# A change to a kernel

A Trainium2 kernel in Tile. Each change is traced through the code before it is run; then its result is given, and at the end why.

## The inputs

From the reference program:

~~~python
kernel_name = 'mk_gnn_resnorm_d1_gnn_r8_608c05'
~~~

The reference program's inputs, by name, type and shape:

~~~text
x: float32 [6250, 256]
src: int32 [200000]
dst: int32 [200000]
L0_gnn_W_gc: float32 [256, 256]
L0_gnn_b_gc: float32 [256]
L0_gnn_W_res: float32 [256, 256]
L0_gnn_b_res: float32 [256]
L0_gnn_Wg: float32 [256, 64]
L0_gnn_bg: float32 [64]
L0_gnn_w1: float32 [64, 256, 512]
L0_gnn_b1: float32 [64, 512]
L0_gnn_w2: float32 [64, 512, 256]
L0_gnn_b2: float32 [64, 256]
L0_gnn_gamma: float32 [256]
L0_gnn_beta: float32 [256]
~~~

## The kernel

This version passes the check below. Parts that the changes do not touch are left out, as marked.

~~~python
from contextlib import ExitStack
import concourse.bass as bass
import concourse.tile as tile
from concourse import mybir
from concourse.bass import ds
from concourse.masks import make_identity
from concourse._compat import with_exitstack
F32 = mybir.dt.float32
F32R = mybir.dt.float32r
BF16 = mybir.dt.bfloat16
FP16 = mybir.dt.float16
I32 = mybir.dt.int32
# ... lines 13 to 20 left out
PSUM = bass.MemoryType.PSUM
DRAM = bass.MemoryType.DRAM
# ... lines 23 to 26 left out
N = 6250
TP = 125
NT = N // TP
D = 256
H = 512
E = 64
# ... lines 33 to 36 left out
NGR = 1568
NGU = -(-NE // 128)
WIN = 128
WIDE = WIN + 4
ACW = N + WIN
# ... lines 42 to 46 left out
NU = -(-NT // 3)
MAGIC = 12582912.0
LEAD = 6.0
MARGIN = 48
# ... lines 51 to 57 stand in the diff
MOST = -(-FIRST // 128)
HAVE = [max(r for r, s in SIZES if s > 128 * k) for k in range(1, MOST)]
ENDS = [r + sum(min(r, h) for h in HAVE) for r in HAVE]
COLS = E + sum(HAVE)
FULL = CAP // 128
# ... lines 63 to 67 left out
def _place(r):
    return r + sum(min(r, h) for h in HAVE), 1 + sum(r < h for h in HAVE), next(s for a, s in SIZES if r < a)
def _packed():
    def quarters(r):
        s = _place(r)[2]
        return -(-(s % 128) // 32) if s > 128 else 0
    ones, twos, threes = ([r for r in range(E) if quarters(r) == q] for q in (1, 2, 3))
    assert len(ones) >= len(threes)
# ... lines 76 to 78 left out
    half = len(twos) // 2
    pairs = [(a, b, 96) for a, b in zip(threes, [r for r in ones if r not in left])]
    return pairs + [(a, b, 64) for a, b in zip(twos[:half], twos[half:2 * half])]
PACKED = _packed()
# ... lines 83 to 85 left out
def _plan():
# ... lines 87 to 99 left out
    while us < (NGU - g) * 2.0:
        best = None
        for w in range(2, 12):
            for k in range(1, 12):
# ... lines 104 to 112 left out
                if best is None or c / (n * k) < best[0]:
                    best = (c / (n * k), k, w, n)
        c, k, w, n = best
        dense.append((g, k, w, n))
# ... lines 117 to 119 left out
    while g < NGU:
        k = 1
        while g + k < NGU and span(g, k + 1) <= WIN:
            k += 1
        gather.append((g, k))
# ... lines 125 to 128 left out
ND = len(DENSE)
WMAX = max(c[2] for c in DENSE)
NPM = -(-max(c[3] for c in DENSE) // 8) * 8
NC = ND + len(GATHER)
# ... lines 133 to 139 left out
ABOVE = [NT] + [-(-int(_node(c[0]) + WIN + MARGIN) // TP) for c in GATHER[:-1]]
LOW = [b * TP for b in BELOW] + [0] * len(GATHER)
HIGH = [N] * ND + [a * TP - WIN for a in ABOVE[1:]] + [N]
@with_exitstack
def gnn_moe_kernel(ctx, tc, x_in, x_turned, src, dst, bases, nexts, firsts, parts, lasts, runs, W_gc, b_gc, W_res, b_res, Wg, bg, w1, b1, w2, b2,
# ... lines 145 to 150 stand in the diff
    def node_rows(ap, t0, n):
        return ap[t0 * TP:(t0 + n) * TP, :].rearrange("(t p) d -> p t d", p=TP)
    def node_dma(eng, to_sbuf, tile_ap, rows):
        for a, b in ((0, 112), (112, TP)):
# ... lines 155 to 158 left out
    def node_load(eng, tile_ap, ap, t0, n):
        rows, d = ap.shape
        whole = n if (t0 + n - 1) * TP + 128 <= rows else n - 1
        if whole:
            at = ap[t0 * TP:t0 * TP + 128, :]
            step = at.ap[0][0]
            eng.dma_start(out=tile_ap[:, :whole, :], in_=bass.AP(at.tensor, at.offset, [[step, 128], [TP * step, whole], [1, d]]))
        if whole < n:
            node_dma(eng, True, tile_ap[:TP, whole:n, :], node_rows(ap, t0 + whole, 1))
    def bcast_rows(ap, n):
        return ap.rearrange("(o d) -> o d", o=1).to_broadcast([n, ap.shape[0]])
    def f32(ap):
        return ap.bitcast(F32)
    dram = ctx.enter_context(tc.tile_pool(name="dram", bufs=1, space=DRAM))
# ... lines 173 to 175 left out
    x_dram = dram.tile([N, D], F32, name="x_dram")
    mis_dram = dram.tile([128, NGR], F32, name="mis_dram")
    y_dram = dram.tile([2 * N + 128 * COLS, D], F32, name="y_dram")
    const = ctx.enter_context(tc.tile_pool(name="const", bufs=1))
    ident = const.tile([128, 128], F32, name="ident")
    make_identity(nc, ident)
    iota_f = const.tile([128, 128], F32, name="iota_f")
    G.iota(iota_f, pattern=[[1, 128]], base=0, channel_multiplier=0,
# ... lines 184 to 190 left out
    G.iota(pidx, pattern=[[0, 1]], base=0, channel_multiplier=1,
           allow_small_or_imprecise_dtypes=True)
# ... lines 193 to 207 left out
    with tc.using_default_side("right"):
        staying = tc.tile_pool(name="stay", bufs=1)
        stay = staying.__enter__()
    w_gc = picked.bitcast(F32)[:, :2 * D].rearrange("p (k d) -> p k d", k=2)
    with tc.tile_pool(name="edges", bufs=1) as ep, \
            tc.tile_pool(name="ps_s", bufs=1, space=PSUM) as ps_s, \
            tc.tile_pool(name="ps_g", bufs=1, space=PSUM) as ps_g, ExitStack() as later:
# ... lines 215 to 239 left out
        EARLY_P = KEPT - 2
        early_p = [ep.tile([TP, 2, 2, D], F32, name=f"p{j}", tag=f"h{j}") for j in range(EARLY_P // 2)]
        pair_of = {}
        late_p = list(range(EARLY_P, NT // 2))
# ... lines 244 to 277 left out
        with tc.tile_pool(name="left", bufs=1) as le, tc.tile_pool(name="late", bufs=1) as lp, tc.tile_pool(name="both", bufs=2) as bp, \
                tc.tile_pool(name="deg", bufs=1) as dp, tc.tile_pool(name="hot", bufs=2) as hp, \
                tc.tile_pool(name="ps_deg", bufs=1, space=PSUM) as ps_deg, \
                tc.tile_pool(name="ps_a", bufs=2, space=PSUM) as ps_a:
# ... lines 282 to 284 left out
            hi = lp.tile([128, NGR], F32, name="hi", tag="b")
# ... lines 286 to 296 left out
            first = le.tile([128, NC], F32, name="first")
# ... lines 298 to 363 left out
            fold = dp.tile([128, NT], F32, name="fold")
            half = dp.tile([128, 1], F32, name="half")
# ... lines 366 to 553 left out
        def ranked(o, tmp, pick, rk, n):
            first = V.tensor_tensor(tmp, pick, rk[:, :, None, :].to_broadcast([TP, n, 2, E]), ALU.mult).ins
# ... lines 556 to 558 left out
        def paired(ap):
            return ap.rearrange("p (c r) -> p c r", r=2)[:, :, None, :]
        def rows_of_slots(q, t0, j):
            shape = [TP, TB // 2, 128, 2]
# ... lines 563 to 588 left out
        with tc.tile_pool(name="xs", bufs=1) as xs, tc.tile_pool(name="res", bufs=1) as rsp, \
                tc.tile_pool(name="hotg", bufs=3) as hg, tc.tile_pool(name="rows", bufs=1) as rp, \
                tc.tile_pool(name="hotc", bufs=2) as hc, tc.tile_pool(name="cnt", bufs=1) as cp, \
                tc.tile_pool(name="ps_c", bufs=5, space=PSUM) as ps_c:
# ... lines 593 to 596 left out
            z_left, x_left = z_left_in[:TP], x_left_in[:TP]
            early = flat[(ND - 1) % 2]
# ... lines 599 to 604 left out
            lo_all = wp.tile([128, 3, PAIRS // 2, 128, 2], U16, name="lo")
# ... lines 606 to 622 left out
            def fetch(r, idx):
                G.indirect_dma_start(out=f32(r[:, :2 * D]), out_offset=None, in_=h_dram[:, :],
                                     in_offset=bass.IndirectOffsetOnAxis(ap=idx, axis=0))
# ... lines 626 to 672 left out
                bank = ps_c.tile([128, 512], F32, name="pc")[:TP].rearrange("p (u d) -> p u d", u=2)
# ... lines 674 to 697 left out
            def lo_of(q):
                if q < NQ:
                    lo = lo_bufs[q % 3]
# ... lines 701 to 726 left out
                        live["bank"] = ps_c.tile([128, 512], F32, name="pc")
# ... lines 728 to 748 left out
            def copied_in(c, parts):
                w, bank = DENSE[c][2], []
                for j, pc in parts:
# ... lines 752 to 756 left out
                    if c == 0 and j == 0:
                        puts_of[c].append(put_in(words[0][:, :, :w], pc).ins)
                        continue
                    if j == 0:
                        step = nc.values_load(step_i[0:1, c:c + 1], engines=(DVE_E,), min_val=0, max_val=WIN - 1,
                                              skip_runtime_bounds_check_because="clipped to the window")
                        put = put_in(words[c % 2][:, :, 1:w], pc[:, :, 1:])
                        to, had = words[c % 2][:, :, 0:1], words[(c - 1) % 2][:, :, ds(step, 1)]
                    else:
                        put = put_in(words[c % 2][:, :, 1:][:, :, ds(at, w - 1)], pc[:, :, 1:])
# ... lines 767 to 769 left out
                    bank.append((to, pc[:, :, 0:1], had))
                    puts_of[c].append(put.ins)
                to_add.append((c, bank, len(puts_of[c]), live["step"]))
            def added(c, bank, upto):
                for to, more, had in bank:
# ... lines 775 to 779 left out
                    adds_of[c].append(add)
            def multiply(c, t):
                sm, ok = banks[c % 2], okc[:, c:c + 1]
                T.matmul(sm, counts[:, t, :], hrow(t), start=(t == 0), stop=(t == NT - 1))
                if t == 1:
                    nc.sync.dma_start(out=row_sums.bitcast(I32), in_=words[c % 2][TP:TP + 1, :, :WIN])
                if t == 12:
                    V.tensor_copy(row_sums, row_sums.bitcast(I32))
                if t == (26 if c >= ND - 2 else 22):
                    live["resd"] = rsp.tile([WIN, D + 2], F32, name="resd")
                    by = banks[(c + 1) % 2][:, 2 * D - 2:]
# ... lines 791 to 797 stand in the diff
                    read_right()
                if t == 3 and c:
                    taken(c - 1)
                if (c, t) == (ND - 1, NT - 1):
                    taken(c)
            def read_right():
                whole, each = nmis[:, 0:1], nmis[:TP, 1:2]
                bank = ps_c.tile([128, 512], F32, name="pc")
                T.transpose(bank[:, :128], whole.to_broadcast([128, 128]), ident)
                T.transpose(bank[:, 128:128 + TP], each.to_broadcast([TP, 128]), ident[:TP, :TP])
# ... lines 808 to 822 left out
            def last_rows():
                pw, res = banks[ND % 2][:, :D + 2], ends_met["dense"]
                T.matmul(pw, over_last, ends_met["gather"], start=True, stop=True)
# ... lines 826 to 842 stand in the diff
                return ta, tb, [(a, b, o) for a, b, o in ((0, ta, 0), (tb, NT, ta), (ta, tb, NT - tb + ta)) if a < b]
            def left_rows():
                ta, tb, _ = left_tiles()
# ... lines 846 to 852 stand in the diff
                for t0 in range(ta, tb, 2):
                    n = min(2, tb - t0)
                    node_load(nc.sync if t0 == ta else nc.scalar, z_left_in[:, t0 - ta:t0 - ta + n, :], z_dram, t0, n)
            def early_tables():
                G.tensor_scalar(part_of[:, 1:2], pidx, float(E), None, op0=ALU.is_ge)
                G.tensor_scalar(part_of[:, 0:1], pidx, float(E), None, op0=ALU.is_lt)
                G.tensor_scalar(expert_of, part_of[:, 1:2], -float(E), pidx, op0=ALU.mult, op1=ALU.add)
                for j in range(2):
                    G.tensor_scalar(fold[:, j, :], iota_f[:, :E], expert_of, None, op0=ALU.is_equal)
                G.memset(ones_e, 1.0)
                G.memset(before[:, 0:1], 0.0)
            def early_counts(n=NT):
                bank = ps_c.tile([128, 512], F32, name="pc")
                T.matmul(bank[:, :n], fold.rearrange("p j e -> p (j e)"), count_in[:, :n], start=True, stop=True)
                V.tensor_copy(counts_e[:, :n], bank[:, :n])
                V.tensor_tensor_scan(before[:, 1:n + 1], ones_e[:, :n], counts_e[:, :n], 0.0, op0=ALU.mult, op1=ALU.add)
                bases(base_m[:, :n], before[:, :n], early_hi[:, :n], early_lo[:, :n], part_of)
# ... lines 870 to 876 stand in the diff
                    G.tensor_copy(tile_e[:, o:o + b - a], iota_f[:TP, a:b])
# ... lines 878 to 886 stand in the diff
                ta, tb, spans = left_tiles()
                for i in range(TB):
                    t = next(a + t0 + i - o for a, b, o in spans if o <= t0 + i < o + b - a)
# ... lines 890 to 915 stand in the diff
                for a, b, o in some:
                    based(ps, base_m[:, a:], a, b, o - lo, a)
                live["slots"] = lambda: slots(ps, lo, hi - lo, [(rank_in[:, :, a:b], o) for a, b, o in some], rank, carry, turn_of)
            def early_slots():
                live.pop("slots")()
            def first_units():
# ... lines 922 to 930 stand in the diff
                xr = xs.tile([128, 2, D], F32, name="xr2")[:TP]
                node_dma(nc.sync, True, z[:, :n, :], rows_z)
                node_dma(nc.sync, True, xr[:, :n, :], rows_r)
                return z, xr
            def pair_load(t0):
                z = xs.tile([128, 2, D + 2], F32, name="z")
                xr = xs.tile([128, 2, D], F32, name="xr2")
                node_load(nc.sync, z, z_dram, t0, 2)
                node_load(nc.sync, xr, r_dram, t0, 2)
# ... lines 940 to 954 left out
            def x_turn(bank, xr, n):
                for u in range(n):
                    for k in range(2):
                        T.transpose(bank[:, (2 * u + k) * TP:(2 * u + k + 1) * TP], xr[:, u, k * 128:(k + 1) * 128],
                                    ident[:TP, :TP])
# ... lines 960 to 1093 left out
            def dense():
                made_of = 1
                cuts = [0, 9, NU, NU + 9, 2 * NU, 2 * NU + 8, NT]
                def both(t):
# ... lines 1098 to 1116 left out
                for c in range(1, ND):
                    g0, k, w, n = DENSE[c]
                    for j in range(n):
                        at = 1 + j * 23 // n if c == 1 else NT * (c - 2) + 24 + j * NT // n
                        for g in range(g0 + j * k, g0 + j * k + k):
                            if g % PAIRS == 0 or g == g0:
                                run = todo.setdefault(at, [])
                            run.append(g)
# ... lines 1125 to 1129 left out
                def step_us(c):
                    te, ve = (0.7 * a + 0.3 * b for a, b in zip(spent(c + 1), spent(c + 2)))
                    return max(te / 0.83, ve / (0.93 if c else 0.72)) / NT
                for c in range(ND):
                    for t in range(NT):
# ... lines 1135 to 1143 left out
                        if c == 0 and made_of <= NT + 3:
                            yield 1.4, lambda t=made_of: both(t)
# ... lines 1146 to 1152 left out
                        if c == ND - 1 and t in EARLY_STEPS:
                            yield 0.0, EARLY_STEPS[t]
                        yield step_us(c), lambda c=c, t=t: multiply(c, t)
                        if t == 32:
                            yield 0.0, lambda c=c: finished(c + 1)
# ... lines 1158 to 1170 stand in the diff
            lead = sum(us for us, _ in work[:before_rows]) + LEAD
            every = (sum(us for us, _ in work) - lead - 5.0) / len(rows)
            batch = {}
            def hot_rows(n):
# ... lines 1175 to 1178 left out
                hot = hg.tile([128, HB, WIN], F32R, name="hot")
                V.tensor_tensor(hot[:, :m, :], keyg[:, g - GD:g - GD + m, None].to_broadcast([128, m, WIN]),
                                iota_f[:, None, :].to_broadcast([128, m, WIN]), ALU.is_equal)
                for u in range(m):
                    batch[n + u] = (hot[:, u, :], n + m if u == 0 else None)
            def gather(n):
                i, g = rows[n]
                g0, k = GATHER[i]
                if g == g0:
                    live["pg"] = ps_g.tile([WIN, D + 2], F32, name="pg", padded_shape=[WIN, 512])
                hot, further = batch.pop(n)
                if further is not None:
# ... lines 1191 to 1197 left out
                if g == g0 + k - 1:
                    if not top:
                        T.matmul(live["pg"], live["overg"], ends_met["gather"], start=False, stop=True)
                    res = rsp.tile([WIN, D + 2], F32, name="resg")
# ... lines 1202 to 1211 left out
            for us, run in work:
                run()
                now += us
                while n < len(rows) and now > max(lead + n * every, held):
# ... lines 1216 to 1219 left out
            for n in range(n, len(rows)):
                gather(n)
            last_rows()
# ... lines 1223 to 1228 stand in the diff
            ge = later.enter_context(tc.tile_pool(name="gen", bufs=1))
            again = later.enter_context(tc.For_i(0, n_redo, 1))
            n_wipe = nc.values_load(wipe, min_val=0, max_val=1,
# ... lines 1232 to 1239 left out
            with tc.For_i(0, n_groups, 1) as gi:
# ... lines 1241 to 1255 left out
                pe = ps_c.tile([128, 2, 128], F32, name="pe", tag="pc", padded_shape=[128, 2, 256])
                for k in range(2):
                    T.transpose(pe[:, k, :], ends[:, k:k + 1].to_broadcast([128, 128]), ident)
# ... lines 1259 to 1272 left out
                    at = ge.tile([128, 1], F32, name="at")
# ... lines 1274 to 1310 left out
            ta, tb, spans = left_tiles()
# ... lines 1312 to 1314 left out
    xpool = ctx.enter_context(tc.tile_pool(name="xpool", bufs=1))
    x_all = xpool.tile([128, NT, D], F32, name="x")
    x = x_all[:TP]
    rpool = ctx.enter_context(tc.tile_pool(name="route", bufs=1))
    ids = rpool.tile([128, COLS], I32, name="ids")
    dest = rpool.tile([128, COLS], I32, name="dest")
# ... lines 1321 to 1332 left out
    rtp = tc.tile_pool(name="rt", bufs=1)
    rt = rtp.__enter__()
    NB = tb - ta
    NA = NT - NB
    for a, b, o in spans:
        G.tensor_copy(tile_b[:, o:o + b - a], iota_f[:TP, a:b])
    for j in range(2):
        G.tensor_scalar(digit[:, j:j + 1], pidx[:TP], 2.0, float(j + 1), op0=ALU.mult, op1=ALU.add)
    dump = rt.tile([128, COLS], F32, name="dump")
    G.iota(dump, pattern=[[128, COLS]], base=2 * N + 1, channel_multiplier=1,
           allow_small_or_imprecise_dtypes=True)
    G.tensor_copy(dump8, dump[:, :FULL])
    assert COLS <= 128
    G.tensor_copy(first_of, iota_f[:TP, :E])
    for h in HAVE:
        G.tensor_tensor(first_of[:, :h], first_of[:, :h], iota_f[:TP, :h], ALU.add)
        G.tensor_scalar(first_of[:, h:], first_of[:, h:], float(h), None, op0=ALU.add)
    lower = rt.tile([128, E], F32, name="lower")
    G.tensor_scalar(lower, iota_f[:, :E], expert_of, None, op0=ALU.is_lt)
    number = rt.tile([E, 128], F32, name="number")
    G.tensor_copy(number, pidx[:E].to_broadcast([E, 128]))
    falls = rt.tile([E, 2, len(SIZES)], F32, name="falls")
# ... lines 1355 to 1357 left out
    beside = {a: b for a, b, _ in PACKED}
    pack_of = {r: i for i, p in enumerate(PACKED) for r in p[:2]}
    alone = [[r] for r in range(E) if r not in pack_of]
    units = ([u for u in alone if _place(u[0])[1] == 1], [list(PACKED[(7 * i + 6) % len(PACKED)][:2]) for i in range(len(PACKED))],
             [u for u in alone if _place(u[0])[1] > 1])
    turns = [r for _, _, u in sorted(((i + 0.5) / len(us), k, u) for k, us in enumerate(units) for i, u in enumerate(us)) for r in u]
    assert sorted(turns) == list(range(E))
    ids_of_pack = rpool.tile([128, len(PACKED)], I32, name="ids_of_pack")
# ... lines 1366 to 1371 stand in the diff
    def with_tiles(q_t, q, t0, tiles=None):
        V.tensor_tensor(q_t, q, paired((tile_b if tiles is None else tiles)[:, t0:t0 + TB]).to_broadcast([TP, TB // 2, 128, 2]), ALU.mult)
    def blocks_of(cols, blk_b, t0, j, n):
        shape = [TP, TB // 2, n, 2]
        V.tensor_tensor(cols, paired(blk_b[:, j, t0:t0 + TB]).to_broadcast(shape),
                        iota_2[:TP, None, 1:n + 1, :].to_broadcast(shape), ALU.is_equal)
    def numbers(id_t, id_p, q_t, q_p, cols, t0, j):
        for i in range(TB):
            t = t0 + i
            edge = dict(start=(t == 0 and j == 0), stop=(t == NT - 1 and j == 1))
            T.matmul(id_t, q_t[:, i // 2, :, i % 2], cols[:, i // 2, :, i % 2], **edge)
            T.matmul(id_p, q_p[:, i // 2, :, i % 2], cols[:, i // 2, :, i % 2], **edge)
    def table(pool, id_t, id_p, blk_b, n):
        for t0, j in UNITS:
            q, q_p, q_t = (pool.tile([TP, TB // 2, 128, 2], BF16, name=name) for name in ("q", "q_p", "q_t"))
            rows_of_slots(q, t0, j)
            with_digits(q_p, q, j)
            with_tiles(q_t, q, t0)
# ... lines 1390 to 1396 stand in the diff
        idf = pool.tile([128, n], F32, name="idf")
        V.scalar_tensor_tensor(idf, id_t, float(2 * TP), idp, op0=ALU.mult, op1=ALU.add)
# ... lines 1399 to 1404 stand in the diff
        return pair
    def last_column(r):
        c, n, _ = _place(r)
        return c + n - 1
    def pack_tables(pair, bank):
        cols = [(last_column(a), last_column(b), at) for a, b, at in PACKED]
        o = 0
        while o < len(cols):
# ... lines 1413 to 1415 left out
            while da > 0 and db > 0 and o + m < len(cols) and cols[o + m] == (a + m * da, b + m * db, at):
                m += 1
            for lo, n, c, d in ((0, at, a, da), (at, 128 - at, b, db)):
                d = d if m > 1 else 1
                T.matmul(bank[lo:lo + n, :, o:o + m], ident[:n, :n], pair[:n, :, c:c + (m - 1) * d + 1:d], start=True, stop=True)
# ... lines 1421 to 1446 left out
    logit_p = ps_x.tile([TP, 8, E], F32, name="logit_p")
# ... lines 1448 to 1451 left out
    late_p = ps_x.tile([128, 512], F32, name="late_p")
    base_p = late_p[:TP, :4 * NB].rearrange("p (t k) -> p t k", k=4)
    own_p, order_p = place_p[:, :E], fold_p[:, :E]
    past_of = [p[:TP, 2 * E:2 * E + 2 * NT].rearrange("p (t j) -> p t j", j=2) for p in (place_p, late_p)]
    made_q, digits = dict(made_ahead), []
    early_ones = [tile_e, digit_e]
    def unit_rows(u):
        t0, j = u
        q = rt2.tile([TP, TB // 2, 128, 2], BF16, name="q", bufs=5)
        q_p, q_t = (rt.tile([TP, TB // 2, 128, 2], BF16, name=f"{name}{t0}_{j}") for name in ("q_p", "q_t"))
        rows_of_slots(q, t0, j)
        digits.append((q_p, q, j))
        made_q[u] = (q_t, q_p, q)
    by_columns = []
    def unit_tiles(u):
        if u in ((20, 0), (30, 1)):
            by_columns.append(u)
            return
        with_tiles(made_q[u][0], made_q[u][2], u[0], *early_ones[:1])
    unit_steps = [(run, u) for u in UNITS[EARLY_UNITS:] for run in (unit_rows, unit_tiles)]
    def unit(n):
        for _ in range(min(n, len(unit_steps))):
            run, u = unit_steps.pop(0)
            run(u)
    def digits_due(n=99):
        while digits and n:
            with_digits(*digits.pop(0), *early_ones[1:])
            n -= 1
        while by_columns and n:
            u = by_columns.pop(0)
            tiles_by_columns(made_q[u][0], made_q[u][2], u[0])
    nc.sync.dma_start(out=b1row, in_=b1)
    s_in = xt.tile([TP, HOME], F32, name="s_in", bufs=1)
    V.tensor_scalar_max(s_in[:, :NB], z_left[:, :NB, D], 1.0)
    S.activation(s_in[:, :NB], s_in[:, :NB], AF.Sqrt)
# ... lines 1487 to 1492 stand in the diff
        turn(t)
# ... lines 1494 to 1503 stand in the diff
    digits_due(1)
    logit = xt.tile([TP, NB, E], F32, name="logit", bufs=1)
    best = xt.tile([TP, NB, 8], F32, name="best", bufs=1)
    besti = xt.tile([TP, NB, 8], U32, name="besti", bufs=1)
    eb = rt.tile([TP, NB, 2], BF16, name="eb")
    pick = rt.tile([TP, NB, 2, E], BF16, name="pick")
    counts_l = rt.tile([128, NB], BF16, name="counts_l")
    turned_p = {}
    def chosen(a, n):
# ... lines 1513 to 1517 left out
        one_of(pick[:, a:a + n], eb[:, a:a + n], n)
        pt = turned_p[a] = wide_bank()[:, :n * (TP + 1)].rearrange("p (t c) -> p t c", t=n)
        for u in range(n):
# ... lines 1521 to 1530 stand in the diff
        T.matmul(rank_p[:, :NB, :], below_b, pick[:, :, j, :], start=(j == 0), stop=(j == 1))
    for a, n in pieces:
        S.copy(pick_t[:, ta + a:ta + a + n, :], turned_p[a][:, :, :TP], saturate=False)
    counts_f = rt.tile([128, NB + 1], F32, name="counts_f")
    V.tensor_copy(counts_f[:, 0:1], before[:, NT:])
    V.tensor_copy(counts_f[:, 1:], counts_p)
    before_l = rt.tile([128, NB + 1], F32, name="before_l")
# ... lines 1538 to 1543 stand in the diff
    unit(1)
    scr = rt.tile([128, E], F32, name="scr")
    more_of = rt.tile([128, 1], F32, name="more_of")
    V.scalar_tensor_tensor(scr, own_p, own, ones[:, :E], op0=ALU.is_gt, op1=ALU.mult, accum_out=more_of)
    place = rt.tile([128, 1], F32, name="place")
    V.scalar_tensor_tensor(scr, own_p, own, lower, op0=ALU.is_equal, op1=ALU.mult, accum_out=place)
    V.tensor_add(place, place, more_of)
    first_b = rt.tile([128, 1], F32, name="first_b")
    for k, h in enumerate(HAVE):
        V.scalar_tensor_tensor(first_b, place, float(h), first_b if k else place, op0=ALU.min, op1=ALU.add)
    first_m = rt.tile([128, 2], BF16, name="first_m")
    V.tensor_scalar(first_m, part_of, first_b, None, op0=ALU.mult)
    digits_due()
    SPLIT = 2 * TB
    def pasts(lo, hi):
        for a, b, o in spans:
            for t in range(a, b):
                if lo <= o + t - a < hi:
                    T.matmul(past_of[lo > 0][:, o + t - a, :], pick_t[:, t, :], first_m, start=True, stop=True)
    lack = rt.tile([TP, 2, NT], F32, name="lack")
    col = rt.tile([TP, 2, NT], F32, name="col")
    blk_b = rt.tile([TP, 2, NT], BF16, name="blk_b")
    def columns_of(lo, hi):
        l, c, p, b = (v[:, :, lo:hi] for v in (lack, col, past_of[lo > 0].rearrange("p t j -> p j t"), turn_of))
        for k, end in enumerate(ENDS):
            V.scalar_tensor_tensor(l, p, float(end), l if k else b, op0=ALU.is_ge, op1=ALU.add)
        V.scalar_tensor_tensor(c, p, 1.0, b, op0=ALU.add, op1=ALU.add)
        V.scalar_tensor_tensor(blk_b[:, :, lo:hi], l, float(MOST), c, op0=ALU.is_lt, op1=ALU.mult)
    pasts(0, SPLIT)
    bases(base_l, before_l[:, :NB], late_hi, late_lo, part_of)
    at_place = rt.tile([E, E], F32, name="at_place")
    V.tensor_scalar(at_place, iota_f[:E, :E], place[:E], None, op0=ALU.is_equal)
    T.matmul(order_p, number, at_place, start=True, stop=True)
# ... lines 1577 to 1580 left out
    id_t = wide_bank()[:, :COLS]
    id_p = wide_bank()[:, :COLS]
# ... lines 1583 to 1595 left out
    G.tensor_scalar(valid, blk, float(FULL), None, op0=ALU.is_lt)
# ... lines 1597 to 1602 left out
    with tc.using_default_side("right"):
        wtp, gxp = tc.tile_pool(name="wt", bufs=3), tc.tile_pool(name="gx", bufs=8)
        wp, gx = wtp.__enter__(), gxp.__enter__()
# ... lines 1606 to 1610 left out
    def layer_weights(at, engines=(SP_E,)):
# ... lines 1612 to 1616 left out
    def layer_bias(at, er=None):
# ... lines 1618 to 1634 left out
    for k, r in enumerate(turns[:3]):
        firsts_of.append((layer_weights(order[0:1, r:r + 1])[0],))
        if k < 2:
            seconds_of.append(second_weights(order[0:1, r:r + 1]))
    def means():
        for t in range(ta, tb):
            T.matmul(fold_p[:TP, :D], ones[:TP, :TP], x[:, t, :], start=(t == ta), stop=(t == tb - 1))
        b1_p = fold_p[:, D:].rearrange("p (k e) -> p k e", k=4)
        for k in range(4):
            T.transpose(b1_p[:, k, :], b1row[:, k * 128:(k + 1) * 128], ident[:E, :E])
        S.copy(b1T, b1_p)
        S.activation(c0, fold_p[:TP, :D], AF.Copy, scale=1.0 / ((tb - ta) * TP))
    for k, u in enumerate(UNITS[EARLY_UNITS:]):
        while (unit_tiles, u) in unit_steps:
# ... lines 1649 to 1654 left out
        if k == 0:
            S.copy(top[:, ta:tb, :], best[:, :, :2])
# ... lines 1657 to 1660 left out
    slots_of = rt.tile([E, 1], F32, name="slots_of")
    V.scalar_tensor_tensor(scr[:E, :len(SIZES)], falls[:, 0, :], place[:E], falls[:, 1, :], op0=ALU.is_gt,
                           op1=ALU.mult, accum_out=slots_of)
    over = rt.tile([E, 1], F32, name="over")
# ... lines 1665 to 1676 stand in the diff
    rt2p.__exit__(None, None, None)
    xtp.__exit__(None, None, None)
    xwp.__exit__(None, None, None)
# ... lines 1680 to 1685 left out
    with tc.tile_pool(name="ex", bufs=2) as xp, \
            tc.tile_pool(name="ps_t", bufs=1, space=PSUM) as ps_t, \
            tc.tile_pool(name="ps_h", bufs=4, space=PSUM) as ps_h, \
            tc.tile_pool(name="ps_y", bufs=2, space=PSUM) as ps_y:
        written = []
        def free_of_last(w):
            written.append(w)
            if len(written) > AHEAD:
                for u in written[-AHEAD:-1]:
                    tc.declare_no_dep(w, u, reason="different rows of y_dram")
                tc.add_manual_dep(w, written[-AHEAD - 1].name, SYNCED, reason="the fourth write before")
        def kept(really):
            def start(**kw):
# ... lines 1699 to 1707 stand in the diff
                xgs.append(xg)
            return xgs
        guest_rows = {}
        def turned_in(xgs, ns, m, r=None):
            pt = ps_t.tile([128, 2, 512], F32, name="pte")
            for k, (xg, n) in enumerate(zip(xgs, ns)):
                for kk in range(2):
                    T.transpose(pt[:, kk, k * 128:k * 128 + n], xg[:n, kk * 128:(kk + 1) * 128], ident[:n, :n])
            if r in guest_rows:
                xgT, m = guest_rows.pop(r), m // 128 * 128
# ... lines 1718 to 1720 left out
            if r in beside:
                g, at = beside[r], PACKED[pack_of[r]][2]
                to = guest_rows[g] = xp.tile([128, 2, FIRST], F32, name="xgT", bufs=3)
                k, n = divmod(_place(g)[2], 128)
# ... lines 1725 to 1727 left out
        def first_layer(w1s, b1_e, xgT, m, paired=False):
            hT = xp.tile([128, 4, FIRST], F32, name="hT")
            apart = m % 128 if paired else 0
            end = None
            if paired:
                end = ends[made_of[0] % 4]
                if made_of[0] < 4:
                    S.activation(end, iota_f[:, None, :96].to_broadcast([128, 4, 96]), AF.Copy, scale=0.0)
# ... lines 1736 to 1758 left out
            py = ps_y.tile([128, D], F32, name="py")
# ... lines 1760 to 1765 left out
        def second_layer(w2s, b2s, hT, to, m, static):
            def block(k):
                n = min(128, m - k * 128)
                py = ps_y.tile([128, D], F32, name="py")
# ... lines 1770 to 1772 left out
                write_rows(py, [(0, n, b2s)], to[k], n, k == 0 and static, static)
            return [lambda k=k: block(k) for k in range(len(to))]
        def expert(at, idc, to, m):
            w1s, b1_e = first_weights(at)
            w2s, b2s = second_weights(at)
            hT, pieces = first_layer(w1s, b1_e, turned_in(rows_in(idc, [m], False), [m], m), m)
            for run in pieces + second_layer(w2s, b2s, hT[0], to, m, False):
                run()
        def columns(tab, e):
            c, n, m = _place(turns[e])
            return [tab[:, c + k:c + k + 1] for k in range(n)]
        slots_of_turn = [_place(r)[2] for r in turns]
        def blocks_in(e):
            r, m = turns[e], slots_of_turn[e]
            at = columns(ids, e)
            ns = [min(128, m - k * 128) for k in range(len(at))]
            if r in beside:
                at[-1], ns[-1] = ids_of_pack[:, pack_of[r]:pack_of[r] + 1], 128
            elif r in pack_of:
# ... lines 1792 to 1798 stand in the diff
        def slotted():
            rows = [fetched(e) for e in range(EARLY)]
            xgTs = [columned(rows[0], 0)]
            for e in range(-1, E):
                if e >= 0:
                    ahead(e)
                if 0 <= e < E - EARLY:
                    rows.append(fetched(e + EARLY))
                first, second = [], []
                if e + 1 < E:
                    paired = turns[e + 1] in pack_of
                    hT, first = first_layer(*firsts_of[e + 1], xgTs[e + 1], slots_of_turn[e + 1], paired)
                    hTs.append(hT)
                if e >= 0:
                    to = columns(dest, e)
                    second = second_layer(*seconds_of[e], hTs[e][0], to[:-1] if turns[e] in pack_of else to, slots_of_turn[e], True)
                    if turns[e] in beside.values():
                        second.append(lambda e=e: side_by_side(e - 1, e))
                for run in first[:2]:
                    run()
                if e + 2 < E:
                    xgTs.append(columned(rows[e + 2], e + 2))
                if e == 1:
# ... lines 1822 to 1825 left out
                    for a, b, o in spans:
# ... lines 1827 to 1830 left out
                for k in range(4):
                    for run in second[k:k + 1] + first[2 + k:3 + k]:
# ... lines 1833 to 1836 left out
                    G.tensor_tensor(fb[:, t0:t0 + n, :], fb[:, t0:t0 + n, :],
                                    bet[:, None, :].to_broadcast([TP, n, D]), ALU.add)
        def ahead(e):
# ... lines 1840 to 1845 stand in the diff
                if n > 0:
                    node_load(nc.sync, fb_all[:, t0:t0 + n, :], x_in, t0, n)
            if e + 2 < E:
                seconds_of.append(second_weights(order[0:1, turns[e + 2]:turns[e + 2] + 1]))
            if e + 3 < E:
                firsts_of.append(first_weights(order[0:1, turns[e + 3]:turns[e + 3] + 1]))
        with tc.manual_schedule(engines={PE_E, ACT_E, DVE_E, SP_E}):
            as_written.append(True)
# ... lines 1854 to 1857 left out
        with tc.For_i(0, n_left, 1), tc.tile_pool(name="all", bufs=1) as ap:
# ... lines 1859 to 1862 left out
            with tc.For_i(0, E, 1) as r:
# ... lines 1864 to 1869 left out
                id_t = ps_h.tile([128, FIRST], F32, name="id_h", tag="ph")[:, :FULL]
                id_p = ps_y.tile([128, D], F32, name="id_y", tag="py")[:, :FULL]
                table(ap, id_t, id_p, mine_b, FULL)
                ids8 = ap.tile([128, FULL], I32, name="ids8")
                dest8 = ap.tile([128, FULL], I32, name="dest8")
                tokens(ap, id_t, id_p, dump8, FULL, ids8, dest8)
                with tc.For_i(0, FULL, 1) as i:
                    idc = xp.tile([128, 1], I32, name="idc")
                    V.tensor_copy(idc, ids8[:, ds(i, 1)])
# ... lines 1879 to 1884 left out
    with tc.tile_pool(name="fin", bufs=1) as fp, tc.tile_pool(name="gat", bufs=7) as gp, \
            tc.tile_pool(name="fl", bufs=2) as fl, \
            tc.tile_pool(name="ps_m", bufs=1, space=PSUM) as ps_m, \
            tc.tile_pool(name="ps_e", bufs=1, space=PSUM) as ps_e, tc.tile_pool(name="ps_f", bufs=4, space=PSUM) as ps_f, tc.manual_schedule():
# ... lines 1889 to 1975 left out
        V.tensor_scalar(scale, scale, 0.0, BN_EPS, op0=ALU.max, op1=ALU.add)
# ... lines 1977 to 1982 left out
        def scaled(p):
            if p < LAST:
                xs = x_all[:TP + 1, 2 * p:2 * p + 2, :]
                run = (V if p < OWN else G).tensor_tensor(xs, xs, scale[:, None, :].to_broadcast([TP + 1, 2, D]), ALU.mult).ins
                if p == OWN:
                    tc.add_manual_dep(run, part["scaled"], SYNCED, reason="VectorE has its own scalings first")
# ... lines 1989 to 2044 left out
def kernel(**inputs):
# ... lines 2046 to 2052 left out
    def put(name, a):
        arrays[f"in_{name}_dram"] = a
        args.append(nc.dram_tensor(f"in_{name}_dram", a.shape, _mybir.dt.from_np(a.dtype), kind="ExternalInput").ap())
# ... lines 2056 to 2092 left out
~~~

## The check

Each version is built for the chip and then run in the instruction-level simulator with its race detector on. The run must end, and the outputs must be finite and agree with the reference within bounds. A version can fail by a data race, a semaphore race, a deadlock, NaN or inf, wrong values, a read of memory that it has not written, or a refusal by the build. The simulator fills memory that was never written with NaN and refuses most reads of bytes that still belong to an earlier tile. Tile gives a tile its slot at its first write; tiles of one tag take their slots in the order in which the code first writes them, while other ready work may be reordered; a deadlock over slots is found when the kernel is built. The race detector takes semaphore waits and drains, with what follows from them, as order. Queue order serves between TensorE's matmuls and transposes, except in the row-tile case below; on another engine it does not order a compute instruction's write after an earlier compute instruction's read, whatever the distance. It also counts as data races, when nothing orders them, two engines on one PSUM bank and 32-partition quadrant, reads included; two matmuls from different row tiles of one tiling mode into one bank and quadrant; and two Pool instructions in which different Q7 cores both read or both write the same 16 partitions, the cores being counted from each operand's start partition. A wait on an engine's compute instruction covers its earlier compute instructions. Most reads of SBUF or PSUM bytes last written under another tensor's name are refused, padding included.

## Change 1, to the kernel above

~~~diff
--- before.py
+++ after.py
@@ -51,7 +51,7 @@
 HOME = 4
 TB = 10
 EARLY_UNITS = 3
-KEPT_TAGS = (6, 9)
+KEPT_TAGS = (6, 9, 11)
 SIZES = ((1, 416), (2, 400), (3, 368), (5, 352), (7, 320), (10, 288), (12, 272), (17, 256), (21, 240), (25, 224), (31, 208),
          (34, 192), (40, 176), (45, 160), (46, 144), (50, 128), (63, 112), (64, 80))
 FIRST = max(s for r, s in SIZES)
@@ -145,6 +145,9 @@
                    gamma, beta, out):
     nc = tc.nc
     V, S, G, T = nc.vector, nc.scalar, nc.gpsimd, nc.tensor
+    def idle_products(bank, n):
+        for _ in range(n):
+            T.matmul(bank, ident[:, :bank.shape[0]], iota_f, start=True, stop=True)
     def floor_div(o, v, by):
         V.tensor_scalar(o, v, 1.0 / by, 0.5 / by - 0.5, op0=ALU.mult, op1=ALU.add)
         V.tensor_scalar(o, o, MAGIC, MAGIC, op0=ALU.add, op1=ALU.subtract)
@@ -791,7 +794,7 @@
                     T.matmul(by, row_sums, two, start=True, stop=True)
                     S.activation(live["resd"][:, D:], by, AF.Copy, scale=ok)
                     S.copy(all_sums[:, c:c + 1], by[:, 0:1])
-                if (c, t) == (ND - 1, 28):
+                if (c, t) == (ND - 1, 23):
                     V.tensor_reduce(nmis[:, 0:1], all_sums, AX.X, ALU.add)
                     V.tensor_reduce(nmis[:TP, 1:2], read_sums, AX.X, ALU.add)
                 if (c, t) == (ND - 1, 44):
@@ -826,17 +829,26 @@
                 V.tensor_tensor(res, pw, res, ALU.add)
                 sums_done(res, ND - 1)
             made = {"below": 0, "above": NT, "gathered": len(GATHER)}
-            at_early = [0]
+            at_early, tables = [0], []
             def kept(n, dt=F32):
                 n = n // 2 if dt == BF16 else n
                 o = at_early[0]
                 at_early[0] += -(-n // 8) * 8
-                return early[:, o:o + n].bitcast(dt) if dt != F32 else early[:, o:o + n]
-            part_of, expert_of, before = kept(2), kept(1), kept(NT + 1)
-            fold = kept(2 * E, BF16).rearrange("p (j e) -> p j e", j=2)
-            ones_e, counts_e, early_hi, early_lo = (kept(NT) for _ in range(4))
-            base_m = kept(4 * NT, BF16).rearrange("p (t k) -> p t k", k=4)
-            rank, carry, turn_of = (kept(2 * NT)[:TP].rearrange("p (j t) -> p j t", j=2) for _ in range(3))
+                return tables[0][:, o:o + n].bitcast(dt) if dt != F32 else tables[0][:, o:o + n]
+            part_of = expert_of = before = fold = ones_e = counts_e = early_hi = early_lo = base_m = None
+            rank = carry = turn_of = digit_e = tile_e = over_last = None
+            def early_places():
+                nonlocal part_of, expert_of, before, fold, ones_e, counts_e, early_hi, early_lo, base_m
+                nonlocal rank, carry, turn_of, digit_e, tile_e, over_last
+                tables.append(stay.tile([128, 4 * D], F32, name="tables", tag=f"h{KEPT_TAGS[0]}"))
+                part_of, expert_of, before = kept(2), kept(1), kept(NT + 1)
+                fold = kept(2 * E, BF16).rearrange("p (j e) -> p j e", j=2)
+                ones_e, counts_e, early_hi, early_lo = (kept(NT) for _ in range(4))
+                base_m = kept(4 * NT, BF16).rearrange("p (t k) -> p t k", k=4)
+                rank, carry, turn_of = (kept(2 * NT)[:TP].rearrange("p (j t) -> p j t", j=2) for _ in range(3))
+                digit_e, tile_e = kept(2)[:TP], kept(NT, BF16)[:TP]
+                over_last = kept(WIN)
+                assert at_early[0] <= 4 * D
             def left_tiles():
                 ta, tb = made["below"], made["above"]
                 assert tb - ta <= HOME
@@ -846,7 +858,7 @@
                 node_load(nc.sync, x_left_in[:, :tb - ta, :], r_dram, ta, tb - ta)
             def left_biased():
                 ta, tb, _ = left_tiles()
-                G.tensor_tensor(x_left[:, :tb - ta, :], x_left[:, :tb - ta, :],
+                V.tensor_tensor(x_left[:, :tb - ta, :], x_left[:, :tb - ta, :],
                                 bsum[:, None, :].to_broadcast([TP, tb - ta, D]), ALU.add)
             def left_loads():
                 ta, tb, _ = left_tiles()
@@ -870,7 +882,6 @@
             def none_left():
                 ta, tb, _ = left_tiles()
                 G.memset(count_in[:, ta:tb], 0.0)
-            digit_e, tile_e = kept(2)[:TP], kept(NT, BF16)[:TP]
             def early_digits():
                 ta, tb, spans = left_tiles()
                 for a, b, o in spans:
@@ -878,9 +889,8 @@
                 for j in range(2):
                     G.tensor_scalar(digit_e[:, j:j + 1], pidx[:TP], 2.0, float(j + 1), op0=ALU.mult, op1=ALU.add)
             lo_flat = lo_all.rearrange("p i c m r -> p (i c m r)").bitcast(BF16)
-            over_last = kept(WIN)
-            spaces = [[lo_flat[:TP, i * 128 * TB:(i + 1) * 128 * TB] for i in range(2)], [kept(128 * TB, BF16)[:TP] for _ in range(2)]]
-            assert at_early[0] <= NU * WIDE
+            spaces = [[lo_flat[:TP, i * 128 * TB:(i + 1) * 128 * TB] for i in range(2)], None,
+                      [early.bitcast(BF16)[:TP, i * 128 * TB:(i + 1) * 128 * TB] for i in range(2)]]
             def early_edge():
                 V.tensor_scalar(over_last, iota_f, shift[:, ND:ND + 1], None, op0=ALU.is_equal)
             def tiles_by_columns(q_t, q, t0):
@@ -890,26 +900,23 @@
                     S.activation(q_t[:, i // 2, :, i % 2], q[:, i // 2, :, i % 2], AF.Copy, scale=float(t))
             def early_unit(i):
                 t0, j = i // 2 * TB, i % 2
-                if len(spaces) <= i:
-                    spaces.append([stay.tile([128, 4 * D], F32, name=f"early{tag}", tag=f"h{tag}").bitcast(BF16)[:TP, :128 * TB]
-                                   for tag in KEPT_TAGS])
+                if spaces[i] is None:
+                    spaces[i] = [stay.tile([128, 4 * D], F32, name=f"early{tag}", tag=f"h{tag}").bitcast(BF16)[:TP, :128 * TB]
+                                 for tag in KEPT_TAGS[1:]]
                 q = hc.tile([128, PAIRS // 2, NU * WMAX, 2], BF16, name="hotk")
                 q = q.rearrange("p c m r -> p (c m r)")[:TP, :128 * TB]
                 q, q_t, q_p = (v.rearrange("p (t m r) -> p t m r", t=TB // 2, r=2) for v in (q, *spaces[i]))
                 rows_of_slots(q, t0, j)
                 S.activation(q_p, q, AF.Copy, scale=digit_e[:, j:j + 1])
                 made_ahead[t0, j] = (q_t, q_p)
-                if i:
-                    tiles_by_columns(q_t, q, t0)
+                V.tensor_tensor(q_t, q, paired(tile_e[:, t0:t0 + TB]).to_broadcast([TP, TB // 2, 128, 2]), ALU.mult)
+            def early_bases(half):
+                if half == 0:
+                    spans, lo, hi = [(0, 2 * TB, 0), None], 0, 2 * TB
                 else:
-                    live["tiles"] = lambda: V.tensor_tensor(
-                        q_t, q, paired(tile_e[:, t0:t0 + TB]).to_broadcast([TP, TB // 2, 128, 2]), ALU.mult)
-            def early_tiles():
-                live.pop("tiles")()
-            def early_bases(half):
-                ta, tb, spans = left_tiles()
-                assert ta >= 2 * TB
-                lo, hi = ((0, 2 * TB), (2 * TB, NT - tb + ta))[half]
+                    ta, tb, spans = left_tiles()
+                    assert ta >= 2 * TB
+                    lo, hi = 2 * TB, NT - tb + ta
                 ps = ps_c.tile([128, 512], F32, name="pc")[:TP, :4 * (hi - lo)].rearrange("p (t k) -> p t k", k=4)
                 some = [(max(a, a + lo - o), min(b, a + hi - o), max(o, lo)) for a, b, o in spans[:-1]]
                 some = [(a, b, o) for a, b, o in some if a < b]
@@ -922,9 +929,7 @@
                 early_counts(2 * TB)
                 early_bases(0)
                 early_slots()
-                early_unit(0)
-                early_tiles()
-                for i in range(1, EARLY_UNITS):
+                for i in range(EARLY_UNITS):
                     early_unit(i)
             def x_load(rows_z, rows_r, n):
                 z = xs.tile([128, 2, D + 2], F32, name="z")[:TP]
@@ -1158,13 +1163,16 @@
                         yield 0.0, lambda c=c: further(c)
                         if 4 <= t < (44 if c >= ND - 2 else NT):
                             yield 0.0, lambda c=c, t=t: x_step(c, t)
-            def at_22():
+            def at_2():
+                early_places()
+                early_tables()
+            def at_10():
+                left_rows()
                 none_left()
-                early_tables()
                 early_digits()
-            EARLY_STEPS = {20: left_rows, 22: at_22, 25: lambda: early_counts(2 * TB), 27: lambda: early_bases(0), 28: early_slots,
-                           29: lambda: early_unit(0), 30: early_tiles, 32: early_edge, 36: left_biased, 40: lambda: early_unit(1),
-                           43: lambda: early_unit(2), 46: early_counts}
+            EARLY_STEPS = {2: at_2, 6: lambda: early_counts(2 * TB), 9: lambda: early_bases(0), 10: at_10, 11: early_slots,
+                           12: lambda: early_unit(0), 13: lambda: early_unit(1), 20: left_biased, 24: early_edge, 30: lambda: early_unit(2),
+                           46: early_counts}
             work = list(dense())
             rows = [(i, g) for i, (g0, k) in reversed(list(enumerate(GATHER))) for g in range(g0, g0 + k)]
             before_rows = next(i for i, (_, run) in enumerate(work) if run is begin_rows)
@@ -1223,6 +1231,7 @@
             left_loads()
             early_bases(1)
             early_slots()
+            idle_products(ps_c.tile([128, 512], F32, name="pc")[:, :128], 16)
             manual.close()
             n_redo = nc.values_load(redo, min_val=0, max_val=1,
                                     skip_runtime_bounds_check_because="a flag")
@@ -1366,6 +1375,7 @@
     dest_of_pack = rpool.tile([128, len(PACKED)], I32, name="dest_of_pack")
     firsts_of, seconds_of = [], []
     as_written = [True]
+    first_rows_of = [[], []]
     UNITS = [(t0, j) for t0 in range(0, NT, TB) for j in range(2)]
     def with_digits(q_p, q, j, digits=None):
         S.activation(q_p, q, AF.Copy, scale=(digit if digits is None else digits)[:, j:j + 1])
@@ -1390,7 +1400,7 @@
             cols = pool.tile([TP, TB // 2, n, 2], BF16, name="cols")
             blocks_of(cols, blk_b, t0, j, n)
             numbers(id_t, id_p, q_t, q_p, cols, t0, j)
-    def tokens(pool, id_t, id_p, dump, n, ids, dest):
+    def tokens(pool, id_t, id_p, dump, n, ids, dest, first=False):
         pair = pool.tile([128, 2, n], F32, name="idp")
         idp, to = pair[:, 0, :], pair[:, 1, :]
         S.copy(idp, id_p)
@@ -1399,6 +1409,15 @@
         V.tensor_scalar(idp, idf, -1.0, 0.0, op0=ALU.add, op1=ALU.max)
         floor_div(idp, idp, 2)
         V.tensor_copy(ids, idp)
+        for e in range(2 if first else 0):
+            c, k, m = _place(turns[e])
+            k -= turns[e] in pack_of
+            for i in range(k):
+                n = min(128, m - i * 128)
+                xg = gx.tile([128, D], F32, name="xg")
+                G.indirect_dma_start(out=xg[:n], out_offset=None, in_=x_dram[:, :],
+                                     in_offset=bass.IndirectOffsetOnAxis(ap=ids[:n, c + i:c + i + 1], axis=0))
+                first_rows_of[e].append(xg)
         V.scalar_tensor_tensor(to, idf, 0.0, dump, op0=ALU.is_equal, op1=ALU.mult)
         V.scalar_tensor_tensor(to, idf, -1.0, to, op0=ALU.add, op1=ALU.add)
         V.tensor_copy(dest, to)
@@ -1487,6 +1506,7 @@
     unit(1)
     V.reciprocal(s_in[:, :NB], s_in[:, :NB])
     digits_due()
+    idle_products(late_p[:, 256:384], 8)
     for t in range(ta, tb):
         u = t - ta
         V.scalar_tensor_tensor(x[:, t, :], z_left[:, u, :D], s_in[:, u:u + 1], x_left[:, u, :], op0=ALU.mult, op1=ALU.add)
@@ -1494,10 +1514,12 @@
         if u > 1:
             route(t - 2)
     node_dma(nc.sync, False, x[:, ta:tb, :], node_rows(x_dram, ta, tb - ta))
-    for a, b in ((0, ta), (tb, NT)):
-        for t0 in range(a, b, 10):
-            n = min(10, b - t0)
-            node_load(nc.sync, x_all[:, t0:t0 + n, :], x_dram, t0, n)
+    x_loads = [(t0, min(10, b - t0)) for a, b in ((0, ta), (tb, NT)) for t0 in range(a, b, 10)]
+    def x_rows():
+        t0, n = x_loads.pop(0)
+        node_load(nc.sync, x_all[:, t0:t0 + n, :], x_dram, t0, n)
+    while x_loads[0][0] < ta:
+        x_rows()
     unit(2)
     for t in range(max(ta, tb - 2), tb):
         route(t)
@@ -1521,10 +1543,13 @@
             T.matmul(pt[:, u, :], pick[:, a + u].rearrange("p j e -> p (j e)"), ident_1, start=True, stop=True)
         S.copy(counts_l[:, a:a + n], pt[:, :, TP])
     pieces = [(a, min(2, NB - a)) for a in range(0, NB, 2)]
+    idle_products(late_p[:, 256:384], 2)
     chosen(*pieces[0])
     unit(1)
     for p in pieces[1:]:
+        idle_products(late_p[:, 256:384], 7)
         chosen(*p)
+    idle_products(late_p[:, 256:384], 2)
     counts_p = ps_x.tile([128, 512], F32, name="ptx", bufs=3)[:, :NB]
     T.matmul(counts_p, fold.rearrange("p j e -> p (j e)"), counts_l, start=True, stop=True)
     for j in range(2):
@@ -1538,6 +1563,7 @@
     V.tensor_tensor_scan(before_l, ones[:, :NB + 1], counts_f, 0.0, op0=ALU.mult, op1=ALU.add)
     own = before_l[:, NB:]
     T.transpose(own_p, own[:E].to_broadcast([E, 128]), ident[:E, :E])
+    idle_products(late_p[:, 256:384], 8)
     late_hi = rt.tile([128, NB], F32, name="late_hi")
     late_lo = rt.tile([128, NB], F32, name="late_lo")
     base_l = rt.tile([128, NB, 4], BF16, name="base_l")
@@ -1665,12 +1691,14 @@
     V.tensor_tensor(over, own[:E], slots_of, ALU.is_gt)
     pn = rank_p.rearrange("p t e -> p (t e)")[:, 0:1]
     T.matmul(pn, ones[:E, :TP], over, start=True, stop=True)
+    idle_products(logit_p.rearrange("p t e -> p (t e)")[:, :128], 8)
     for k, r in enumerate(turns[:3]):
         firsts_of[k] += (layer_bias(order[0:1, r:r + 1]),)
-    both = tokens(rt, id_t, id_p, dump, COLS, ids, dest)
+    both = tokens(rt, id_t, id_p, dump, COLS, ids, dest, True)
     V.tensor_scalar(nleft, pn[0:1, :], 0.0, None, op0=ALU.is_gt)
     S.activation(g1[:, 0:1], g2[:, 0:1], AF.Gelu)
     pack_tables(both, late_p[:, :2 * len(PACKED)].rearrange("p (k c) -> p k c", k=2))
+    idle_products(logit_p.rearrange("p t e -> p (t e)")[:, :128], 4)
     manual.__exit__(None, None, None)
     as_written.clear()
     psp.__exit__(None, None, None)
@@ -1699,9 +1727,9 @@
                 w = G.indirect_dma_start(**kw)
                 return tc.keep_in_program_order(w) if really else w
             return start
-        def rows_in(idc, ns, static=True):
-            xgs = []
-            for at, n in zip(idc, ns):
+        def rows_in(idc, ns, static=True, have=()):
+            xgs = list(have)
+            for at, n in list(zip(idc, ns))[len(xgs):]:
                 xg = gx.tile([128, D], F32, name="xg")
                 kept(static)(out=xg[:n], out_offset=None, in_=x_dram[:, :],
                              in_offset=bass.IndirectOffsetOnAxis(ap=at[:n], axis=0))
@@ -1792,7 +1820,7 @@
                 at, ns = at[:-1], ns[:-1]
             return at, ns
         def fetched(e):
-            return rows_in(*blocks_in(e))
+            return rows_in(*blocks_in(e), have=first_rows_of[e] if e < 2 else ())
         def columned(xgs, e):
             return turned_in(xgs, blocks_in(e)[1], slots_of_turn[e], turns[e])
         hTs = []
@@ -1840,6 +1868,8 @@
             if e == 1:
                 nc.sync.dma_start(out=gam, in_=bcast_rows(gamma, TP + 1))
                 nc.sync.dma_start(out=bet, in_=bcast_rows(beta, TP))
+            if e in (9, 17) and x_loads:
+                x_rows()
             if e % 4 == 2:
                 t0 = e // 4 * 4
                 n = min(4, NT - t0)
~~~

### Trace

1. The hunks, in order.
- `KEPT_TAGS` gains 11; `tables` takes tag h6, the `early{tag}` tiles take h9 and h11.
- `idle_products`: n matmuls of `ident` by `iota_f` into a PSUM slice.
- `multiply`: the two `tensor_reduce` into `nmis` move from `(ND - 1, 28)` to `(ND - 1, 23)`; they read `all_sums` and `read_sums`.
- `kept` now carves from `tables`, a `[128, 4 * D]` tile of `stay`, made in `early_places`.
- `left_biased` moves from GpSimd to VectorE.
- `digit_e`, `tile_e`, `over_last` move into `early_places`; `spaces` is reordered, unit 2 taking `early`.
- `early_unit` always makes `q_t` on VectorE; `early_bases(0)` uses fixed spans.
- `first_units` follows; `EARLY_STEPS` is moved earlier.
- Idle products into a fresh `pc` tile, into `late_p[:, 256:384]` and into `logit_p`.
- `tokens(first=True)` gathers rows for turns 0 and 1 from `x_dram` into `xg`; `rows_in` takes them through `have`.
- The loads of `x_all` from tile `tb` on are deferred to `ahead(9)` and `ahead(17)`.

2. The moved reduce: is all of `all_sums` written when it is read? The writer is `S.copy(all_sums[:, c:c + 1], by[:, 0:1])`, under `if t == (26 if c >= ND - 2 else 22):`. The reader is `V.tensor_reduce(nmis[:, 0:1], all_sums, AX.X, ALU.add)`, over every column.
- c = 0 (for ND above 2): column 0 is written at t = 22.
- A middle c below ND - 2: its column is written at t = 22.
- c = ND - 2: `c >= ND - 2` holds, so the column is written at t = 26 of that pass.
- c = ND - 1: `c >= ND - 2` holds, so column ND - 1 is written at t = 26.

Before the change the reduce ran at t = 28, two steps after this last write. After it, `multiply(ND - 1, 23)` traces the reduce three steps before `multiply(ND - 1, 26)` traces the copy. The diff leaves the `26` as it was.

3. Can scheduling repair that order? Dependencies follow the order in which the code is traced. The reduce is now traced first, so the copy at t = 26 becomes a write after a read: ScalarE is made to wait for the VectorE reduce. The pair is ordered by a semaphore, so it is no race, and it is ordered the wrong way on every schedule. The reduce sees columns 0 to ND - 2 written and column ND - 1 not yet written by the copy. The allocation of `all_sums` lies in lines left out; no printed line clears it or writes that column earlier. On the printed lines, the reduce reads 128 partitions × 4 bytes that are either never written or still belong to an earlier tile.

4. What follows from the read? If the simulator stops at the read, the failure is there. If it hands back NaN, `nmis[:, 0:1]` is NaN and `read_right` at t = 44 transposes it through `whole.to_broadcast([128, 128])`. The rest of `read_right` is left out, so the use of the sum is not traced. The second reduce reads `read_sums[:TP]`; its writers are not printed, and its state at t = 23 stays open.

5. Does `tables` hold its carvings? Each `kept` rounds up to 8 words: part_of 8, expert_of 8, before 51→56, fold 64, four of NT = 50→56 give 224, base_m 100→104, rank, carry and turn_of 3 × 104 = 312, digit_e 8, tile_e 25→32, over_last 128. The sum is 8 + 8 + 56 + 64 + 224 + 104 + 312 + 8 + 32 + 128 = 944, under 4 × 256 = 1024, so the assert holds. Unit 2 needs 2 × 1280 bf16 = 1280 words of `early`; the old assert bounds it by NU × WIDE = 17 × 132 = 2244, which is enough. Each `early{tag}` tile has 2048 bf16 columns for 1280 used.

6. The slots of `stay`: tag h6 is now first written at t = 2 of the last pass, h9 and h11 at t = 13, where h6 and h9 were taken at t = 43 before. With `bufs=1` the earlier holder of each tag must be released first. If `hrow(t)` still reads that holder later in the last pass, the build could find a cycle. The holders and `hrow` are left out, so this cannot be followed and remains a possibility only.

7. The new step order, name by name. `early_places` runs at t = 2, ahead of `early_tables`, which writes part_of, expert_of, fold, ones_e and `before[:, 0:1]`. `early_counts(20)` at 6 writes `before[:, 1:21]`, and `early_bases(0)` at 9 computes `some = [(0, 20, 0)]` with ps width 80. `early_digits` at 10 writes digit_e and tile_e before `early_unit(0)` reads them at 12. Units 0, 1, 2 use (t0, j) = (0, 0), (0, 1), (10, 0), so `tile_e[:, 0:20]`, inside the span (0, ta, 0) as ta ≥ 20. `left_rows` at 10 precedes `left_biased` at 20; VectorE may add SBUF operands that both start at partition 0. Whether `count_in[:, :20]` is complete at t = 6, whether `left_tiles` passes its assert at t = 10 and whether `lo_all` is free at t = 12 rest on omitted lines.

8. Idle products. Both operands are fp32 in SBUF with 128 columns out, within one bank. In `late_p`, columns 256 to 383 miss `base_p` (at most 16 columns), `past_of[1]` (128 to 227) and the pack columns. The Trainium skill, PSUM — Partial Sum Buffer, states that a starting matmul clears the written-bits of the whole bank on the 32-partition quadrants it writes, and leaves the data. All idle products into `late_p` are traced before `pasts`, whose matmuls each start afresh; those writing `base_p` are not printed. Engines sharing a bank within one tile are serialised by Tile. For `logit_p`, `bank.shape[0]` is 125, so `ident[:, :125]` fits, and the logits are spent after `chosen`. The `pc` product is never read. No printed line breaks here.

9. Early gathers. `ids` is written by `V.tensor_copy(ids, idp)` just before them, and `gx` is opened ahead of `tokens`. For a packed rank, k drops by one, leaving the pack block to `rows_in` for a host and nothing for a guest, which matches `blocks_in`. At most 4 blocks per turn fit 8 slots. The reused `n` is not needed afterwards, since `pair` is already shaped.

10. Deferred `x_all` loads: two calls of `x_rows` cover up to 20 tiles from `tb`. With ta ≥ 20 the remainder could exceed that, and `tb` is not computable from the printed lines. This comes far later than step 2 in any case.

11. Weighing. The fault of steps 2 and 3 is certain on every schedule and lies in the last dense pass, ahead of the routing and expert phases. The slot cycle of step 6 and the assert of step 7 would come earlier, at build, yet no printed line shows them. The forecast is a failure at the reduce over `all_sums`, reading column ND - 1 before it is written; a NaN report from the same read is the next likeliest form.

Verdict before the run: it reads memory that it has not written, or goes out of bounds (chance of passing: 10 in 100).

### Result

The version read memory that it had not written, or went out of bounds.

~~~text
RuntimeError: Attempt to read data for sbuf tensor all_sums_2500 (id: 185) accessed memory that's potentially conflicting with
  - hot_row_2285 (line 462, id: 172)
~~~

## Trying a fix

Steps 2 and 3 found this: the refused read of `all_sums_2500`, bytes `hot_row_2285` still holds, is the reduce at `(ND - 1, 23)`, before t = 26 writes the last column. Restoring 28 supplies the order; advancing the copy would alter untouched timing.

~~~diff
--- before.py
+++ after.py
@@ -795,5 +795,5 @@
                     S.activation(live["resd"][:, D:], by, AF.Copy, scale=ok)
                     S.copy(all_sums[:, c:c + 1], by[:, 0:1])
-                if (c, t) == (ND - 1, 23):
+                if (c, t) == (ND - 1, 28):
                     V.tensor_reduce(nmis[:, 0:1], all_sums, AX.X, ALU.add)
                     V.tensor_reduce(nmis[:TP, 1:2], read_sums, AX.X, ALU.add)
~~~

At t = 28 both reduces are traced after the last `S.copy` into `all_sums`, and still ahead of `read_right` at t = 44, as in the passing version. No new tile or byte is added. The remaining risk is a second fault that the refusal hid: the slots of h6, h9 and h11, the early steps, or the deferred loads of `x_all`. None is visible in the printed lines. Chance of passing: 85 in 100.

The patched version passed the check.

The run confirms the cure: with both reduces at `(ND - 1, 28)` the patched version passes; it was not run on a chip. It gives up one hunk, the earlier reduce into `nmis`, and keeps the rest of the change. Moving the copy up to t = 22 in the last pass, together with the `T.matmul(by, row_sums, two, start=True, stop=True)` whose result it reads, is another place to mend, not run; the reduce of `read_sums`, which moves with its neighbour, was not tested alone.

## Why change 1 failed

The deciding rule is Tile's: dependencies follow the order in which the accesses are traced, so a reader traced ahead of its writer makes the writer wait and gets no data from it. Before the change, the step `28` protected the reduce of `all_sums`: it lies two steps after the latest write of a column.

On a chip the same order would add stale bytes into `nmis[:, 0:1]` in place of the last pass's sums; what `read_right` does with that sum is left out, so harm to the output is not settled (not run).

The trace in hindsight. Steps 2 and 3 decide the case, and they hold. The sum 944 and the bound 2244 of step 5 recount correctly.

Step 3 left open whether the bytes were never written or belonged to an earlier tile; the message points to the latter. Step 4's doubt is settled: the simulator stopped at the read.

Steps 6, 7 and 10 rested on left-out lines. The patched version keeps the early `stay` tags, the new `EARLY_STEPS` and the deferred `x_rows`; the slot cycle, a failing `left_tiles` assert and harm from missing loads did not show in its run. The state of `read_sums` at t = 23 stays open, since the patched version no longer reads it there.

To carry over. When a read that spans all columns of a table is moved to an earlier step of an unrolled schedule, compare its new step with the step at which the last column is written, including conditions such as `26 if c >= ND - 2 else 22` that differ for the final passes.
